# A change to a kernel

A Trainium2 kernel in Tile. Each change is traced through the code before it is run; then its result is given, and at the end why.

## The inputs

From the reference program:

~~~python
kernel_name = 'mk_conv_preact_d4_conv_nchw192_7a8d68'
~~~

The reference program's inputs, by name, type and shape:

~~~text
x: float32 [16, 192, 32, 32]
L0_conv_ln_w: float32 [192]
L0_conv_ln_b: float32 [192]
L0_conv_w_up: float32 [192, 768]
L0_conv_b_up: float32 [768]
L0_conv_conv_k: float32 [384, 4]
L0_conv_conv_b: float32 [384]
L0_conv_w_q: float32 [384, 384]
L0_conv_w_k: float32 [384, 384]
L0_conv_w_i: float32 [1152, 12]
L0_conv_b_i: float32 [12]
L0_conv_w_f: float32 [1152, 12]
L0_conv_b_f: float32 [12]
L0_conv_skip: float32 [384]
L0_conv_mh_w: float32 [384]
L0_conv_mh_b: float32 [384]
L0_conv_w_down: float32 [384, 192]
L0_conv_b_down: float32 [192]
L0_conv_w_lin: float32 [192, 192]
L0_conv_b_lin: float32 [192]
L0_conv_conv2_w: float32 [192, 192, 3, 3]
L0_conv_conv2_b: float32 [192]
L0_conv_bn_g: float32 [192]
L0_conv_bn_b: float32 [192]
L1_conv_preproj_w: float32 [6, 32]
L1_conv_preproj_b: float32 [6]
L1_conv_enc_w: float32 [2, 6, 3]
L1_conv_q_w: float32 [2, 6, 3]
L1_conv_k_w: float32 [2, 6, 3]
L1_conv_q_proj_w: float32 [4, 6]
L1_conv_q_proj_b: float32 [4]
L1_conv_k_proj_w: float32 [4, 6]
L1_conv_k_proj_b: float32 [4]
L1_conv_ln_gamma: float32 [4]
L1_conv_ln_beta: float32 [4]
L1_conv_raw_tau: float32 []
L1_conv_attn_gate: float32 []
L2_conv_w_off: float32 [18, 192, 3, 3]
L2_conv_b_off: float32 [18]
L2_conv_w_def: float32 [192, 1, 3, 3]
L3_conv_w_in: float32 [510, 192, 1, 1]
L3_conv_w_dw: float32 [1020, 1, 3, 3]
L3_conv_fft_w: float32 [510, 1, 1, 2, 2]
L3_conv_w_out: float32 [192, 510, 1, 1]
~~~

## The kernel

This version passes the check below. Parts that the changes do not touch are left out, as marked.

~~~python
import math
from contextlib import ExitStack
from types import SimpleNamespace
import numpy as np
import concourse.bass as bass
import concourse.tile as tile
from concourse import mybir
F32 = mybir.dt.float32
I32 = mybir.dt.int32
BF16 = mybir.dt.bfloat16
AF = mybir.ActivationFunctionType
ALU = mybir.AluOpType
AX = mybir.AxisListType
PSUM = bass.MemoryType.PSUM
ACT = {mybir.EngineType.Activation}
DRAM = bass.MemoryType.DRAM
HW = 1024
HS = 512
def groupstats(nc, pool, mm, cn, x):
    st = pool.tile([96, 2, 2, 6], F32, tag="gnst", name="gnst")
    mv = pool.tile([96, 2, 2], F32, tag="gnmv", name="gnmv")
    for k in range(2):
# ... lines 23 to 29 left out
    gm = pool.tile([96, 2], F32, tag="gngm", name="gngm")
    nc.vector.tensor_copy(gm, pg[:96, 0:2])
    dd = pool.tile([96, 2], F32, tag="gndd", name="gndd")
# ... lines 33 to 39 left out
    rs = pool.tile([96, 2], F32, tag="gnrs", name="gnrs")
    nc.scalar.activation(rs, pv[:96, 0:2], AF.Ln, bias=cn.eps5[:96])
    nc.scalar.activation(rs, rs, AF.Exp, scale=-0.5)
    return gm, rs
def groupnorm(nc, pool, mm, cn, x, out):
    gm, rs = yield from groupstats(nc, pool, mm, cn, x)
    nm = pool.tile([96, 2], F32, tag="gnnm", name="gnnm")
    nc.vector.scalar_tensor_tensor(nm, gm, -1.0, rs, ALU.mult, ALU.mult)
    yield 1.5
    for k in range(2):
        xk = x[k] if len(out[k].shape) == 2 else x[k].rearrange("p (r w) -> p r w", w=32)
        nc.scalar.activation(out[k], xk, AF.Identity, bias=nm[:, k:k + 1], scale=rs[:, k:k + 1])
# ... lines 52 to 54 left out
def const_cols(nc, pool, cn, vals):
    t = pool.tile([128, len(vals)], F32, name="constcols")
    for j, (name, v) in enumerate(vals):
        nc.vector.memset(t[:, j:j + 1], v)
        setattr(cn, name, t[:, j:j + 1])
def load(nc, pool, ap, name, eng=None):
    t = pool.tile(list(ap.shape), F32, name=name)
    (eng or nc.sync).dma_start(t, ap)
    return t
def beside(tc, calls):
    first = calls[0]()
    for call in calls[1:]:
        with tc.high_priority():
            ins = call()
        tc.add_manual_dep(ins.ins, first.ins.name,
                          mybir.DependencyInfo(mybir.DependencyClass.NoSync, mybir.DependencyReason.DATA))
def weave(streams):
    streams = [[s[2] if len(s) > 2 else 0.0, s[1], s[0]] for s in streams]
    while streams:
        s = min(streams, key=lambda s: s[0])
        try:
            s[0] += next(s[2]) / s[1]
        except StopIteration:
            streams.remove(s)
def phase_a(tc, d, ydram, stats, cn, nb):
    nc = tc.nc
    with ExitStack() as ctx:
        wp = ctx.enter_context(tc.tile_pool(name="a_w", bufs=1))
        pp = ctx.enter_context(tc.tile_pool(name="a_ps", bufs=3, space=PSUM))
        slots = {"pconv": ("cv", 1), "pdown": ("dz", 1), "pz": ("dz", 1)}
        slots.update({n: ("ch", 2) for n in ("pvt", "pkt", "pinter", "pdc", "pintra", "ph")})
        def mm(name):
            tag, bufs = slots.get(name, ("mm", 2))
            return pp.tile([128, 512], F32, tag=tag, name=name, bufs=bufs)
        se = pp.tile([128, 2, 2, 256], F32, tag="se", name="se", bufs=1)
        dp = ctx.enter_context(tc.tile_pool(name="a_d", bufs=1, space=DRAM))
        gd = dp.tile([2 * nb, 4, 12, 128], F32, name="gd")
        qp = ctx.enter_context(tc.tile_pool(name="a_q", bufs=1))
        sctx = ctx.enter_context(ExitStack())
        sp = sctx.enter_context(tc.tile_pool(name="a_s", bufs=1))
# ... lines 95 to 97 left out
        wq = wp.tile([128, 3, 384], F32, name="wq")
        nc.sync.dma_start(wq, d["w_q"].rearrange("(k p) n -> p k n", p=128))
        wk = wp.tile([128, 3, 384], F32, name="wk")
        nc.sync.dma_start(wk, d["w_k"].rearrange("(k p) n -> p k n", p=128))
        wqk = sp.tile([128, 6, 44], F32, name="wqk")
        nc.sync.dma_start(wqk, d["w_if"][0:768].rearrange("(k p) n -> p k n", p=128))
        wif = wp.tile([128, 3, 44], F32, name="wif")
        nc.sync.dma_start(wif, d["w_if"][768:1152].rearrange("(k p) n -> p k n", p=128))
        bif = load(nc, wp, d["b_if"], "bif")
        wdown = wp.tile([128, 3, 256], F32, name="wdown")
        nc.sync.dma_start(wdown, d["w_down"].rearrange("(k p) n -> p k n", p=128))
        wlin = load(nc, wp, d["w_lin"], "wlin")
        wc2 = wp.tile([128, 5, 4, 192], F32, name="wc2")
        for j, dx in ((0, 0), (3, 2), (1, 1)):
# ... lines 112 to 114 left out
        exp12 = wp.tile([128, 384], F32, name="exp12")
# ... lines 116 to 118 left out
        ones1 = wp.tile([12, 128], F32, name="ones1")
        nc.vector.memset(ones1, 1.0)
        ones2 = wp.tile([128, 2, 128], F32, name="ones2")
        nc.vector.memset(ones2[:, 0, :], 1.0 / 192.0)
        nc.vector.memset(ones2[:, 1, :], 1.0 / 384.0)
        def c192(n):
            return v192[:, :, V192[n]]
        def c128(n, j):
            o = V128[n] + j
            return v128[:, o:o + 1]
        bup = wp.tile([128, 6], F32, name="bup")
# ... lines 130 to 135 left out
        wup2 = wp.tile([128, 2, 768], F32, name="wup2")
# ... lines 137 to 140 left out
        wqT = sp.tile([128, 3, 384], F32, name="wqT")
        nc.sync.dma_start(wqT, d["w_qT"].rearrange("(k p) n -> p k n", p=128))
        wkT = sp.tile([128, 3, 384], F32, name="wkT")
        nc.sync.dma_start(wkT, d["w_kT"].rearrange("(k p) n -> p k n", p=128))
        wg = wp.tile([128, 3, 44], F32, name="wg")
# ... lines 146 to 160 left out
        p1 = ctx.enter_context(tc.tile_pool(name="a_1", bufs=1))
        p2 = ctx.enter_context(tc.tile_pool(name="a_2", bufs=2))
        def t512(name):
            return p2.tile([128, HS], F32, tag="t512", name=name, bufs=4)
        v33_ = []
        for i in range(2):
            t = p1.tile([128, 12, 33], F32, name=f"v33{i}")
            nc.vector.memset(t[:, :, 32:33], 1.0)
            v33_.append(t)
        w12 = p1.tile([76, 512], F32, name="w12")
        nc.vector.memset(w12, 0.0)
        fc = p1.tile([128, 4], F32, name="fc")
        nc.vector.memset(fc, 0.0)
        qbd = p1.tile([128, 3, 2, 128], F32, name="qbd")
        nc.gpsimd.memset(qbd, 0.0)
        yraw_ = [p1.tile([128, 2, 16, 34], F32, name=f"yraw{i}") for i in range(2)]
        for t in yraw_:
            nc.gpsimd.memset(t, 0.0)
        yt = p1.tile([128, 4, 2, 34, 16], F32, name="yt")
        nc.gpsimd.memset(yt, 0.0)
        bn0 = p1.tile([128, nb, 2, 6], F32, name="bn0")
        bn1 = p1.tile([128, nb, 6], F32, name="bn1")
        cst = p1.tile([128, 3, 132], F32, name="cst")
        SC = 32.0 ** -0.5
        tables = "natural_log_exp_and_others"
        nc.scalar.preload_act_table_set(tables)
        def silu(*aps):
            with tc.manual_schedule(engines=ACT):
                nc.scalar.preload_act_table_set("silu_and_others")
                for ap in aps:
                    nc.scalar.activation(ap, ap, AF.Silu)
                nc.scalar.preload_act_table_set(tables)
        xs = [None] * nb
        prev = SimpleNamespace(xin=None, mc=None)
        def norm192(x):
            st = p2.tile([128, 2, 2, 6], F32, tag="gnst", name="gnst")
            mv = p2.tile([128, 2, 2], F32, tag="gnmv", name="gnmv")
# ... lines 198 to 201 left out
            def groups(name, v):
                p = mm(name)
                for k in range(2):
                    for j in range(2):
                        nc.tensor.matmul(p[:, k:k + 1], g192[:, j, k, :], v[:, j:j + 1],
                                         start=(j == 0), stop=(j == 1))
                return p[:, 0:2]
            gm = p2.tile([128, 2], F32, tag="gngm", name="gngm")
            nc.vector.tensor_copy(gm, groups("pgn", mv[:, :, 0]))
            dd = p2.tile([128, 2], F32, tag="gndd", name="gndd")
# ... lines 212 to 214 left out
            rs = p2.tile([128, 2], F32, tag="gnrs", name="gnrs")
# ... lines 216 to 220 left out
        def both(name, w, c0, x):
            p = [mm(name) for _ in range(2)]
            for i in range(2):
                nc.tensor.matmul(p[i], w[:, 0, c0 + i * 128:c0 + (i + 1) * 128], x[:, 0, :], start=True, stop=False)
            beside(tc, [lambda i=i, r=slice(i * 64, i * 64 + 64): nc.tensor.matmul(
                p[i], w[r, 1, c0 + i * 128:c0 + (i + 1) * 128], x[r, 1, :], start=False, stop=True)
                for i in range(2)])
            return p
        def one(name, w, c0, x):
            p = mm(name)
            for k in range(2):
                nc.tensor.matmul(p, w[:, k, c0:c0 + 128], x[:, k, :], start=(k == 0), stop=(k == 1))
            return p
        def front(n, o):
            b, hf = n // 2, n % 2
            if hf == 0:
                x = p1.tile([128, 2, HW], F32, tag="x", name="x")
# ... lines 238 to 248 left out
            hn = p2.tile([128, 2, HS], F32, tag="hn", name="hn")
# ... lines 250 to 260 left out
            xin = p2.tile([128, 3, 3 + HS], F32, tag="xin", name="xin")
# ... lines 262 to 266 left out
            xa = p2.tile([128, 3, HS], F32, tag="xa", name="xa")
# ... lines 268 to 279 left out
            lin = p2.tile([128, 2, HS], F32, tag="lin", name="lin")
# ... lines 281 to 289 left out
            gt = p1.tile([44, HS], F32, tag="gt", name="gt")
# ... lines 291 to 293 left out
            gi = p1.tile([12, HS], F32, tag="gi", name="gi")
            nc.vector.tensor_copy(gi, gt[32:44, :])
            gf = gt[0:12, :]
            lf = p1.tile([12, HS], F32, tag="lf", name="lf")
# ... lines 298 to 301 left out
            m_ = p1.tile([12, 1 + HS], F32, tag="m", name="m")
# ... lines 303 to 307 left out
            mc = p2.tile([12, 1], F32, tag="mc", name="mc")
# ... lines 309 to 320 left out
            wt = p1.tile([12, 4, 128], F32, tag="lf", name="wt")
# ... lines 322 to 325 left out
            mch = p1.tile([12, 4], F32, tag="mch", name="mch")
# ... lines 327 to 331 left out
            qT = p2.tile([128, 3, HS], F32, tag="qT", name="qT")
            kT = p2.tile([128, 3, HS], F32, tag="kT", name="kT")
            for ct in range(3):
# ... lines 335 to 346 left out
                if ct == 1:
# ... lines 348 to 350 left out
                    wtm = p2.tile([128, 4, 76], F32, tag="wtm", name="wtm")
# ... lines 352 to 356 left out
                    fcb = p2.tile([128, 3, 4], F32, tag="fcb", name="fcb")
# ... lines 358 to 363 left out
        def quotients(c, num, ho):
            cs = slice(c * 128, (c + 1) * 128)
            den = p2.tile([128, 12], F32, tag="den", name="den")
# ... lines 367 to 369 left out
            mu = p2.tile([128, 12], F32, tag="mu", name="mu")
            nc.vector.tensor_reduce(mu, num[:, :, 0:32], AX.X, ALU.add)
            nc.vector.tensor_scalar_mul(mu, mu, 1.0 / 32.0)
            hc = p2.tile([128, 12, 32], F32, tag="hc", name="hc")
# ... lines 374 to 378 left out
            vr = p2.tile([128, 12], F32, tag="vr", name="vr")
# ... lines 380 to 417 left out
        def chunks(n, o):
# ... lines 419 to 422 left out
            for c in range(4):
                cs = slice(c * 128, (c + 1) * 128)
                v33 = v33_[c % 2]
                dm = p2.tile([128, 12, 128], F32, tag="dm", name="dm")
# ... lines 427 to 437 left out
                kw = p1.tile([128, 12, 32], F32, tag="kw", name="kw")
# ... lines 439 to 447 left out
                num = p2.tile([128, 12, 33], F32, tag="num", name="num")
# ... lines 449 to 453 left out
                if not (hf == 1 and c == 3):
# ... lines 455 to 460 left out
                    dc = p1.tile([128, 3, 132], F32, tag="dc", name="dc")
# ... lines 462 to 467 left out
                for ct in range(3):
# ... lines 469 to 474 left out
                    pt = p2.tile([128, 512], F32, tag="pt", name="pt")
# ... lines 476 to 487 left out
                if c == 1:
                    sz = p1.tile([128, 3, HS], F32, tag="sz", name="sz")
# ... lines 490 to 496 left out
            late.todo = output(n, o, last, sz)
        def conv(b):
            taps = [(0, 0), (0, 1), (0, 2), (1, 0), (1, 2)]
            assert late.made == b + 1
            for m in range(2):
                rows = 32 if m == 0 else 16
                n = rows * 16
                if m == 0:
                    yo = [t512("yo") for _ in range(2)]
                else:
                    both = t512("yo")
                    yo = [both[:, 0:n], both[:, n:2 * n]]
                for j in (1, 2, 0, 3):
                    pc = mm("pconv")[:, 0:n]
                    for i, (part, dy) in enumerate(taps):
                        if m == 0:
                            nc.tensor.matmul(pc, wc2[:, i, j, 0:128], yt[:, j, part, dy:dy + 32, :],
                                             start=(i == 0), stop=(i == 4))
                        else:
                            beside(tc, [lambda hf=hf: nc.tensor.matmul(
                                pc[hf * 64:hf * 64 + 64], wc2[:, i, j, 128:192],
                                yt[:, j, part, hf * 16 + dy:hf * 16 + dy + 16, :],
                                start=(i == 0), stop=(i == 4)) for hf in range(2)])
                    if j == 1:
                        c1 = t512("c1")[:, 0:n]
                        nc.scalar.activation(c1, pc, AF.Identity, bias=c192("conv2_b")[:, m:m + 1])
                    elif j == 2:
                        nc.vector.tensor_tensor(yo[0], c1, pc, ALU.add)
                        nc.vector.tensor_tensor(yo[1], c1, pc, ALU.subtract)
                    else:
                        o_ = yo[0 if j == 0 else 1]
                        nc.vector.tensor_tensor(o_, o_, pc, ALU.add if j == 0 else ALU.subtract)
                    yield 4.4 if m == 0 else 2.6
                if m == 0:
                    for i in range(2):
                        nc.vector.bn_stats(bn0[:, b, i, :], yo[i])
                        nc.sync.dma_start(ydram[b, 0:128, i, :], yo[i])
                else:
                    nc.vector.bn_stats(bn1[:, b, :], both)
                    for hf in range(2):
                        nc.sync.dma_start(ydram[b, 128:192, :, hf * 256:hf * 256 + 256],
                                          both[hf * 64:hf * 64 + 64].rearrange("p (i n) -> p i n", i=2))
            late.convolved = b + 1
            yield 1.0
        late = SimpleNamespace(todo=[7.2], made=0, convolved=0)
        os_ = [SimpleNamespace() for _ in range(2 * nb)]
        def fronts():
            for n in range(2 * nb):
                yield from front(n, os_[n])
        def recurrences():
            for n in range(2 * nb):
                yield from chunks(n, os_[n])
            yield 3.0
            yield from late.todo
        def convolutions():
            for b in range(nb):
                yield from conv(b)
# ... lines 554 to 558 left out
RV = {"preproj_b": (0, 6), "gamma": (6, 4), "beta": (10, 4), "raw_tau": (14, 1), "gate": (15, 1), "ang": (16, 108)}
def angle_sin(nc, pool, out, v, n, name):
    vi = pool.tile([64, n], I32, name=name + "_i")
    vf = pool.tile([64, n], F32, name=name + "_f")
    nc.vector.tensor_copy(vi, v)
    nc.vector.tensor_copy(vf, vi)
    r = pool.tile([64, n], F32, name=name + "_r")
# ... lines 566 to 573 left out
def circuits(nc, d, cn, p1, p2):
    coef = p2.tile([64, 6, 36], F32, name="q_coef")
    gp, gq, gr, gu, nq, nr = (coef[:, i, :] for i in range(6))
    def gates():
        ang = p1.tile([64, 108], F32, name="ang")
        o, n = RV["ang"]
        nc.sync.dma_start(ang, d["rowvec"][0:1, o:o + n].partition_broadcast(64).rearrange("q o n -> q (o n)"))
        s = p1.tile([64, 108], F32, name="q_s")
        c = p1.tile([64, 108], F32, name="q_c")
        v = p1.tile([64, 108], F32, name="q_v")
        nc.vector.tensor_scalar_mul(v, ang, 0.25 / math.pi)
        angle_sin(nc, p1, s, v, 108, "qs")
        v2 = p1.tile([64, 108], F32, name="q_v2")
# ... lines 587 to 590 left out
        sx, sy, sz = (sv[:, :, a] for a in range(3))
        cx, cy, cz = (cv[:, :, a] for a in range(3))
        def prod(a, b_, name):
            t = p1.tile([64, 36], F32, name=name)
            nc.vector.tensor_mul(t, a, b_)
            return t
# ... lines 597 to 614 left out
    def fresh(tag="q_st"):
        return p2.tile([64, 3, 64], F32, tag=tag, name="qst", bufs=2)
    def gate(st, i, g):
        hi, lo = 1 << i, 32 >> i
        sc_ = slice(g, g + 1)
        def half(x, b_, comp):
            w = x.rearrange("p c (h b l) -> p (c h) b l", h=hi, b=2)
            return w[:, comp * hi:(comp + 2) * hi, b_, :]
        new = fresh()
        tmp = p2.tile([64, 2, 64], F32, tag="q_tmp", name="qtmp", bufs=1)
# ... lines 625 to 638 left out
        new = fresh()
        if j == i + 1:
            def part(x, c_, t_):
                return x.rearrange("p k (h c t l) -> p (k h) c t l", h=1 << i, c=2, t=2)[:, :, c_, t_, :]
            def keep(x):
                return x.rearrange("p k (h c m) -> p (k h) c m", h=1 << i, c=2)[:, :, 0, :]
        else:
            def part(x, c_, t_):
                return x.rearrange("p k (t m c) -> p k t m c", t=2, c=2)[:, :, t_, :, c_]
            def keep(x):
                return x.rearrange("p k (m c) -> p (k m) c", c=2)[:, :, 0]
# ... lines 650 to 653 left out
    def pqc(st, which):
        for dpt in range(2):
            for i in range(6):
                st = gate(st, i, which * 12 + dpt * 6 + i)
                yield 1.0
            for i in range(6):
                st = cnot(st, i, (i + 1) % 6)
                if i % 2:
                    yield 0.5
        return st
    def states():
        st = fresh()
        nc.vector.memset(st, 0.0)
        nc.vector.tensor_copy(st[:, 1, :], cn.ident[0:64, 0:64])
        enc = yield from pqc(st, 0)
        ekeep = p2.tile([64, 3, 64], F32, name="q_enc")
        nc.vector.tensor_copy(ekeep, enc)
        for w in range(2):
            st = yield from pqc(ekeep, 1 + w)
            for r in range(2):
                nc.vector.tensor_copy(cn.lqk[r * 64:r * 64 + 64, w, :], st[:, 1:3, :].rearrange("p c l -> p (c l)"))
            yield 1.0
    gates()
    return states()
def phase_b(tc, d, out, ydram, stats, cn, nb):
    nc = tc.nc
    with ExitStack() as ctx:
        wp = ctx.enter_context(tc.tile_pool(name="b_w", bufs=1))
        p1 = ctx.enter_context(tc.tile_pool(name="b_1", bufs=1))
        p2 = ctx.enter_context(tc.tile_pool(name="b_2", bufs=2))
        dp = ctx.enter_context(tc.tile_pool(name="b_d", bufs=1, space=DRAM))
        pp = ctx.enter_context(tc.tile_pool(name="b_ps", bufs=2, space=PSUM))
        def big(name):
            return pp.tile([128, 1024], F32, tag="big", name=name, bufs=2)
        def mm(name):
            return pp.tile([128, 512], F32, tag="mm", name=name, bufs=2)
        def mmb(name):
            return pp.tile([128, 1024], BF16, tag="mm", name=name, bufs=2)
        def ps(tag):
            return pp.tile([128, 512], F32, tag=tag, name=tag, bufs=1)
        def sb(tag, bufs, n=HW):
            return lambda name: p2.tile([128, n], F32, tag=tag, name=name, bufs=bufs)
        v4, e4, u4 = sb("v4", 5), sb("e4", 3), sb("u4", 3)
        u8 = sb("u8", 2, 2048)
        psit, xp, u384 = sb("psit", 2, HS), sb("xp", 2, HS), sb("u384", 2, 384)
        def pairs(name):
            return p2.tile([128, 2, 192], F32, tag=name, name=name, bufs={"acc": 3, "xt": 2}[name])
        def xtile(name):
            return p2.tile([96, 2, HW], F32, tag="x", name=name, bufs=2)
        v96 = load(nc, wp, d["v96"], "v96b")
        preproj = load(nc, wp, d["preproj"], "preproj")
        rv = wp.tile([128, 16], F32, name="rv")
        nc.sync.dma_start(rv, d["rowvec"][0:1, 0:16].partition_broadcast(128).rearrange("q o n -> q (o n)"))
        def row(n):
            o, m = RV[n]
            return rv[:, o:o + m]
        zsgn = load(nc, wp, d["zsgn"], "zsgn")
        projT = load(nc, wp, d["projT"], "projT")
        woff = wp.tile([96, 2, 9, 32], F32, name="woff")
        nc.sync.dma_start(woff, d["w_off"].rearrange("(k p) t n -> p k t n", p=96))
        wdef = wp.tile([128, 9, 192], F32, name="wdef")
        nc.sync.dma_start(wdef.rearrange("p t c -> p (t c)"),
                          d["w_def"].partition_broadcast(128).rearrange("q o n -> q (o n)"))
        gridb = wp.tile([128, 8, 18], F32, name="gridb")
        nc.sync.dma_start(gridb.rearrange("p t c -> p (t c)"), d["grid"])
        boff = wp.tile([128, 18], F32, name="boff")
        nc.sync.dma_start(boff, d["b_off"].partition_broadcast(128).rearrange("q n o -> q (n o)"))
        nc.vector.tensor_tensor(gridb, gridb, boff.unsqueeze(1).to_broadcast([128, 8, 18]), ALU.add)
        wdw = wp.tile([128, 24, 4], F32, name="wdw")
        nc.sync.dma_start(wdw[:, :, 0:3], d["w_dw"].rearrange("p (n x) -> p n x", x=3))
        nc.vector.tensor_copy(wdw[:, :, 3], wdw[:, :, 2])
        wa, wb, wc, wd = (wdw[:, :, i] for i in range(4))
        nc.vector.tensor_add(wc, wa, wd)
        nc.vector.tensor_add(wb, wb, wc)
        nc.vector.scalar_tensor_tensor(wc, wc, -2.0, wb, ALU.mult, ALU.add)
        wout = wp.tile([128, 2, 2, 192], F32, name="wout")
        nc.sync.dma_start(wout, d["w_out"])
        win = wp.tile([96, 2, 512], F32, name="win")
        nc.sync.dma_start(win, d["w_in"].rearrange("(k p) a n -> p k (a n)", p=96))
        fft = wp.tile([128, 4, 2, 2], F32, name="fft")
# ... lines 734 to 736 left out
        for w in range(2):
            nc.tensor.matmul(pa[:, w * 4:w * 4 + 4], zsgn, projT[:, w, :], start=True, stop=True)
        amat = wp.tile([128, 2, 52], F32, name="amat")
        nc.vector.memset(amat, 0.0)
        nc.vector.tensor_copy(amat[:, :, 20:24], pa[:, 0:8].rearrange("p (a b) -> p a b", a=2))
        projb = load(nc, wp, d["projb"], "projb")
        tw = wp.tile([128, 8], F32, name="tauw")
        raw = row("raw_tau")
        nc.vector.scalar_tensor_tensor(tw[:, 0:1], raw, -1.0, raw, ALU.mult, ALU.min)
        nc.scalar.activation(tw[:, 1:2], tw[:, 0:1], AF.Exp)
        nc.vector.tensor_scalar_add(tw[:, 2:3], tw[:, 1:2], 1.0)
        nc.scalar.activation(tw[:, 3:4], tw[:, 2:3], AF.Ln)
        nc.vector.tensor_scalar(tw[:, 4:5], tw[:, 2:3], -1.0, 1e-30, ALU.add, ALU.max)
        nc.vector.reciprocal(tw[:, 4:5], tw[:, 4:5])
        nc.vector.tensor_mul(tw[:, 3:4], tw[:, 3:4], tw[:, 4:5])
# ... lines 752 to 756 left out
        rtau = wp.tile([128, 2], F32, name="rtau")
        nc.vector.reciprocal(rtau[:, 0:1], tw[:, 3:4])
        nc.vector.tensor_scalar_mul(rtau[:, 1:2], rtau[:, 0:1], -1.0)
        nc.vector.tensor_scalar_mul(rtau[:, 0:1], rtau[:, 0:1], 2.0)
        bnst = v4("bnst")[:96, 0:2 * nb * 12].rearrange("p (k b h s) -> p k b h s", k=2, b=nb, h=2)
        nc.sync.dma_start(bnst, stats.rearrange("(k p) b h s -> p k b h s", p=96))
        bn = wp.tile([96, 2, 2], F32, name="bnmv")
        bsc = wp.tile([96, 2], F32, name="bnsc")
        bsh = wp.tile([96, 2], F32, name="bnsh")
# ... lines 766 to 768 left out
        nc.scalar.activation(bsc, bsc, AF.Exp, scale=-0.5)
# ... lines 770 to 772 left out
        xpad = p1.tile([96, 2, 34, 34], F32, name="xpad")
        nc.gpsimd.memset(xpad, 0.0)
        pad = p1.tile([128, 2, 4, 34 * 16], F32, name="pad")
        nc.gpsimd.memset(pad, 0.0)
        vo = [p1.tile([128, 8, 96], F32, name=f"vo{i}") for i in range(2)]
        for t in vo:
            nc.vector.memset(t[:, :, 32:64], 1.0)
        qp, kp, kdp = (p1.tile([128, n, 128], BF16, name=name) for name, n in (("qp", 8), ("kp", 8), ("kdp", 4)))
        kt_, qt_ = ([p1.tile([128, HW], BF16, name=f"{name}{i}") for i in range(2)] for name in ("kt", "qt"))
        kd = p1.tile([128, HS], BF16, name="kd")
# ... lines 783 to 786 left out
        identb = wp.tile([128, 128], BF16, name="identb")
# ... lines 788 to 791 left out
        for i in range(2):
            t = dp.tile([1156, 768], F32, name=f"xg{i}")
# ... lines 794 to 796 left out
        xnd = dp.tile([nb, 192, HW], F32, name="xnd")
        mxd = dp.tile([nb * 3, 2, 3, 8 * 128], BF16, name="mxd")
        x1d, x2d, x3d = (dp.tile([nb, 192, HW], F32, name=f"x{i}d") for i in range(1, 4))
        def rows(ap):
            return ap.rearrange("p (r w) -> p r w", w=32)
        left = [SimpleNamespace() for _ in range(nb)]
        done = [nb] + [0] * 5
        g = SimpleNamespace(**locals())
        def stream(i, work):
            for b in range(nb):
                assert done[i] > b
                yield from work(g, b, left[b])
                done[i + 1] = b + 1
# ... lines 810 to 812 left out
def vectors(g, b, left):
    nc, cn, p1, p2, d = g.nc, g.cn, g.p1, g.p2, g.d
    big, mm, v4, row = g.big, g.mm, g.v4, g.row
# ... lines 816 to 841 left out
    mu = p1.tile([128, 48], F32, tag="xqm", name="xqm")
# ... lines 843 to 847 left out
    sd = p1.tile([128, 48], F32, tag="xqd", name="xqd")
    nc.vector.tensor_reduce(sd, sq, AX.X, ALU.add)
    nc.vector.tensor_scalar(sd, sd, 1.0 / 5.0, 1e-30, ALU.mult, ALU.max)
    nc.scalar.activation(sd, sd, AF.Ln)
    nc.scalar.activation(sd, sd, AF.Exp, scale=0.5)
    nc.vector.tensor_scalar_add(sd, sd, 1e-6)
    nc.vector.reciprocal(sd, sd)
# ... lines 855 to 857 left out
    with g.tc.manual_schedule(engines=ACT):
        nc.scalar.preload_act_table_set("silu_and_others")
        nc.scalar.activation(xq, xq, AF.Tanh)
        nc.vector.scalar_tensor_tensor(sq, xq, -1.0, xq, ALU.mult, ALU.max)
        nc.scalar.activation(csv[:, :, 1], xq.rearrange("p n q -> p (n q)"), AF.Sin, scale=math.pi / 2)
        nc.scalar.activation(csv[:, :, 0], sq.rearrange("p n q -> p (n q)"), AF.Sin, scale=-math.pi / 2,
                             bias=cn.hpi)
        nc.scalar.preload_act_table_set("natural_log_exp_and_others")
# ... lines 866 to 874 left out
    zr = p1.tile([128, HS], F32, tag="zr", name="zr")
    k8v = k8.rearrange("p (t h) g a -> p t h g a", h=6)
    def products(pr):
        psi = v4("psi").rearrange("p (t h a b) -> p t h a b", t=8, h=2, a=8)
        for hh in range(2):
            nc.vector.tensor_tensor(psi[:, :, hh],
                                    k8v[:, :, pr * 2 + hh, 0, :].unsqueeze(3).to_broadcast([128, 8, 8, 8]),
                                    k8v[:, :, pr * 2 + hh, 1, :].unsqueeze(2).to_broadcast([128, 8, 8, 8]), ALU.mult)
        return psi.rearrange("p t h a b -> p t (h a b)")
    psi = products(0)
    yield 2.0
    for pr in range(3):
        ps = []
        for hf in range(2):
            pt = mm("ppsi")
            for j in range(4):
                nc.tensor.transpose(pt[:, j * 128:(j + 1) * 128], psi[:, hf * 4 + j, :], cn.ident)
            ps.append(g.psit("psiT"))
            nc.scalar.activation(ps[hf], pt, AF.Identity)
            yield 2.0
        prob = {}
        for w in range(2):
            for hf in range(2):
                pc = big("pcirc")
                beside(g.tc, [lambda hh=hh, r=slice(hh * 64, hh * 64 + 64): nc.tensor.matmul(
                    pc[:, hh * HS:(hh + 1) * HS], cn.lqk[r, w, :], ps[hf][r, :], start=True, stop=True)
                    for hh in range(2)])
                prob[w, hf] = v4("prob")
                nc.scalar.activation(prob[w, hf], pc, AF.Square)
                yield 2.0
        pz = mm("pz")
        for hh in range(2):
            o = 20 - (pr * 2 + hh) * 4
            beside(g.tc, [lambda w=w, hf=hf, q=(w * 2 + hf) * 32: nc.tensor.matmul(
                pz[q:q + 32, :], g.amat[:, w, o:o + 32], prob[w, hf][:, hh * HS:(hh + 1) * HS],
                start=(hh == 0), stop=(hh == 1)) for w in range(2) for hf in range(2)])
        yield 3.0
        if pr == 0:
            nc.scalar.activation(zr, pz, AF.Identity, bias=g.projb)
        else:
            nc.vector.tensor_tensor(zr, zr, pz, ALU.add)
        if pr < 2:
            psi = products(pr + 1)
        yield 2.0
    pzt = mm("pzt")
    for j in range(4):
        nc.tensor.transpose(pzt[:, j * 128:(j + 1) * 128], zr[:, j * 128:(j + 1) * 128], cn.ident)
    qk = p1.tile([128, 8, 2, 6, 4], F32, tag="qk", name="qk")
    for w in range(2):
        nc.scalar.activation(qk.rearrange("p (f j) w h d -> p f j w (h d)", f=2)[:, :, :, w, :],
                             pzt.rearrange("p (j w f c) -> p w f j c", j=4, w=2, f=2)[:, w, :, :, 0:24], AF.Identity)
    qf = qk.rearrange("p t w h d -> p (t w h) d")
    m4 = p1.tile([128, 96], F32, tag="m4", name="m4")
    nc.vector.tensor_reduce(m4, qf, AX.X, ALU.add)
# ... lines 929 to 932 left out
    nc.vector.tensor_reduce(m4, s4, AX.X, ALU.add)
    nc.scalar.activation(m4, m4, AF.Ln, scale=0.25, bias=cn.eps5)
    nc.scalar.activation(m4, m4, AF.Exp, scale=-0.5)
    nc.vector.tensor_tensor(qf, qf, m4.unsqueeze(2).to_broadcast([128, 96, 4]), ALU.mult)
    nc.vector.tensor_tensor(qf, qf, row("gamma").unsqueeze(1).to_broadcast([128, 96, 4]), ALU.mult)
    nc.vector.tensor_tensor(qf, qf, row("beta").unsqueeze(1).to_broadcast([128, 96, 4]), ALU.add)
    kn = t2[:, 0:192].rearrange("p (t h d) -> p t h d", t=8, h=6)
    nc.vector.tensor_mul(kn, qk[:, :, 1], qk[:, :, 1])
    kr = p1.tile([128, 8, 6], F32, tag="kr", name="kr")
    nc.vector.tensor_reduce(kr, kn, AX.X, ALU.add)
    aug = t2[:, 384:864].rearrange("p (t h c) -> p t h c", t=8, h=6)
    nc.vector.tensor_copy(aug[:, :, :, 0:4], qk[:, :, 0])
    nc.vector.memset(aug[:, :, :, 4], 1.0)
    nc.vector.tensor_scalar_mul(aug[:, :, :, 5:9], qk[:, :, 1], g.rtau[:, 0:1])
    nc.vector.tensor_scalar_mul(aug[:, :, :, 9], kr, g.rtau[:, 1:2])
    nc.vector.tensor_sub(t2[:, 864:984].rearrange("p (t h c) -> p t h c", t=4, h=6), aug[:, 4:8, :, 5:10],
                         aug[:, 0:4, :, 5:10])
    left.parts = p2.tile([128, 3, 600], BF16, tag="parts", name="parts")
    thirds(nc.vector, t2[:, 384:984], [left.parts[:, i, :] for i in range(3)])
    yield 4.0
def thirds(eng, x, parts):
    for i, part in enumerate(parts):
        eng.tensor_copy(part, x)
        if i < 2:
            eng.tensor_sub(x, x, part)
def attention(g):
    nc, cn, p2 = g.nc, g.cn, g.p2
    big, e4, row, left = g.big, g.e4, g.row, g.left
    pairs = [(b, pr) for b in range(g.nb) for pr in range(3)]
    def rows_of(src, dst):
        n = src.shape[1]
        pt = g.mmb("paug")[:, 0:n * 128]
        for j in range(n):
            nc.tensor.transpose(pt[:, j * 128:(j + 1) * 128], src[:, j, :], g.identb)
        nc.scalar.activation(dst, pt, AF.Identity)
    def largest(i):
# ... lines 969 to 997 left out
        mx = p2.tile([128, 2, 8], F32, tag="mx", name="mx")
# ... lines 999 to 1018 left out
        mr = p2.tile([16, 128], F32, tag="mr", name="mr", bufs=1)
        nc.scalar.activation(mr, pm[:16, 0:128], AF.Identity, scale=-1.0)
        mp = p2.tile([16, 3, 128], BF16, tag="mp", name="mp", bufs=1)
# ... lines 1022 to 1028 left out
    def values(i):
        b, pr = pairs[i]
        kT, qT, vo = g.kt_[i % 2], g.qt_[i % 2], g.vo[i % 2]
        for hf in range(2):
            s = slice(hf * HS, (hf + 1) * HS)
            po = []
            def weigh(tt, pe, po=po):
                if tt == 0:
                    po.append(g.ps("pav"))
                beside(g.tc, [lambda hh=hh: nc.tensor.matmul(
                    po[0][hh * 64:hh * 64 + 64], vo[:, tt, hh * 32:hh * 32 + 64],
                    pe[:, hh * HS:(hh + 1) * HS], start=(tt == 0), stop=(tt == 7)) for hh in range(2)])
# ... lines 1041 to 1057 left out
            pc = p2.tile([128, HS], F32, tag="pavc", name="pavc", bufs=1)
            rd = p2.tile([128, HS], F32, tag="rd", name="rd", bufs=1)
            parts = [(slice(0, 32), slice(32, 64)), (slice(96, 128), slice(64, 96))]
            def sums(last=last, weigh=weigh, po=po, pc=pc, rd=rd):
                weigh(*last)
                nc.scalar.activation(pc, po[0], AF.Identity)
                for num, den in parts:
                    nc.scalar.activation(rd[num, :], pc[den], AF.Ln)
                    nc.scalar.activation(rd[num, :], rd[num, :], AF.Exp, scale=-1.0)
# ... lines 1067 to 1095 left out
def offsets(g):
    for b in range(g.nb):
        assert g.done[2] > b and g.done[3] + 2 > b
        spent = 0.0
        for cost in layer2_offsets(g, b, g.left[b]):
            spent += cost
            yield cost
        g.done[5] = b + 1
        while spent < 140.0:
            spent += 1.0
            yield 1.0
def gathers(g):
    late = SimpleNamespace(tail=iter(()))
    for b in range(g.nb):
        assert g.done[5] > b
        yield from layer2_gathers(g, b, g.left[b], late)
    yield from late.tail
def layer2_offsets(g, b, left):
    nc, cn, p1, p2, mm = g.nc, g.cn, g.p1, g.p2, g.mm
# ... lines 1115 to 1121 left out
    def differences(t):
        o = t * 128
        df = p2.tile([96, 2, 418], F32, tag="df3", name="df3")
        dx, dy, dd = df[:, :, 0:162], df[:, :, 162:290], df[:, :, 290:418]
        m, n = min(162, 1155 - o), min(128, 1122 - o)
        if m < 162:
            nc.gpsimd.memset(df[:, :, 0:290], 0.0)
        nc.gpsimd.tensor_sub(dx[:, :, 0:m], flat[:, :, o + 1:o + 1 + m], flat[:, :, o:o + m])
        nc.gpsimd.tensor_sub(dy[:, :, 0:n], flat[:, :, o + 34:o + 34 + n], flat[:, :, o:o + n])
        nc.gpsimd.tensor_sub(dd, dx[:, :, 34:162], dx[:, :, 0:128])
        return dx, dy, dd
# ... lines 1133 to 1136 left out
        dx, dy, dd = ready
# ... lines 1138 to 1148 left out
    po = mm("poffc")
    for t in range(9):
        dy, dx = t // 3, t % 3
# ... lines 1152 to 1164 left out
    pos = p1.tile([128, n], F32, tag="pos", name="pos")
# ... lines 1166 to 1170 left out
    fi = p1.tile([128, n], I32, tag="fi", name="fi")
    nc.vector.tensor_copy(fi, pos)
    fl = p1.tile([128, n], F32, tag="fl", name="fl")
    nc.vector.tensor_copy(fl, fi)
    t1 = p1.tile([128, n], F32, tag="fi", name="t1")
# ... lines 1176 to 1179 left out
    iv = p1.tile([128, n // 2], F32, tag="iv", name="iv")
    nc.vector.scalar_tensor_tensor(iv, flv[:, :, 0], 34.0, flv[:, :, 1], ALU.mult, ALU.add)
    ix = p2.tile([128, n // 2], I32, tag="ix", name="ix")
    nc.vector.tensor_scalar_add(ix, iv, 35.0)
    w2 = p2.tile([128, 2, n // 2], F32, tag="w2", name="w2")
    nc.vector.tensor_copy(w2, pos.rearrange("p (n c) -> p c n", c=2))
    left.ix, left.w2 = ix, w2
    yield 6.0
def layer2_gathers(g, b, left, late):
    nc, cn, p2, mm = g.nc, g.cn, g.p2, g.mm
    xg, ix, w2 = g.xg[b % 2], left.ix, left.w2
    taps = [(block, t) for block in range(4) for t in range(9)]
    def read(n):
        block, t = taps[n]
        part = []
        for j in range(2):
            c = (block * 2 + j) * 9 + t
            gt = p2.tile([128, 768], F32, tag="gt", name="gt", bufs=6)
            nc.gpsimd.indirect_dma_start(out=gt, out_offset=None, in_=xg,
                                         in_offset=bass.IndirectOffsetOnAxis(ap=ix[:, c:c + 1], axis=0))
            part.append((j, gt, c))
        return part
    def tail(block, po):
        df = g.u384("df")
        nc.scalar.activation(df, po[:, 0:384], AF.Identity)
# ... lines 1205 to 1224 left out
        for j, gt, c in part:
            nc.vector.scalar_tensor_tensor(gt[:, 0:384], gt[:, 384:768], w2[:, 1, c:c + 1], gt[:, 0:384],
                                           ALU.mult, ALU.add)
        for j, gt, c in part:
# ... lines 1229 to 1238 left out
def layer3(g, b, left):
    nc, cn, p2 = g.nc, g.cn, g.p2
    mm, u8, u4 = g.mm, g.u8, g.u4
# ... lines 1242 to 1252 left out
    for j in range(2):
        rv_ = sv[j].rearrange("p (k y r w) -> p (k y) r w", k=2, r=2, w=16)
        for i, op in enumerate((ALU.add, ALU.subtract)):
            nc.vector.tensor_tensor(hd[:, i, j, :, :].rearrange("p k (y w) -> p (k y) w", w=16),
                                    rv_[:, :, 0, :], rv_[:, :, 1, :], op)
    yield 7.0
    gm, rs = yield from stats
    nm = p2.tile([96, 2], F32, tag="gnnm", name="gnnm")
    nc.vector.scalar_tensor_tensor(nm, gm, -4.0, rs, ALU.mult, ALU.mult)
    hf_ = hdt.rearrange("p (f k n) -> p f k n", f=4, k=2)
    for k in range(2):
        nc.scalar.activation(hf_[:, 0, k, :], hf_[:, 0, k, :], AF.Identity, bias=nm[:, k:k + 1], scale=rs[:, k:k + 1])
        nc.scalar.activation(hf_[:, 1:4, k, :], hf_[:, 1:4, k, :], AF.Copy, scale=rs[:, k:k + 1])
    yield 2.0
    ge, hev = [], [None, None]
    def rows_in(gt):
        for ab in range(2):
            ph = g.big("phad").rearrange("p (i j n) -> p i j n", i=2, j=2)
            for f in range(4):
                for k in range(2):
                    nc.tensor.matmul(ph[:, f // 2, f % 2, :], g.win[:, k, ab * 256 + gt * 128:ab * 256 + gt * 128 + 128],
                                     hd[:, f // 2, f % 2, k, :], start=(k == 0), stop=(k == 1))
                if f % 2:
                    yield 1.0
            low = [g.u384("low")[:, 0:256] for j in range(2)]
            for j in range(2):
                nc.scalar.activation(low[j], ph[:, 1, j, :], AF.Copy, scale=g.fft[:, 2 + j, ab, gt:gt + 1])
            yield 2.0
            for j in range(2):
                dst = g.pad[:, ab, j, 16:528].rearrange("p (y r w) -> p r y w", r=2, w=16)
                for r, op in enumerate((ALU.add, ALU.subtract)):
                    nc.vector.scalar_tensor_tensor(dst[:, r], ph[:, 0, j, :].rearrange("p (y w) -> p y w", w=16),
                                                   g.fft[:, j, ab, gt:gt + 1], low[j].rearrange("p (y w) -> p y w", w=16),
                                                   ALU.mult, op)
            yield 0.5
    def planes():
        oe = [u4("oe") for ab in range(2)]
        col = lambda ap: ap.rearrange("p (y w) -> p y w", w=16)
        for o, op in enumerate((ALU.subtract, ALU.add)):
            for ab in range(2):
                nc.vector.tensor_tensor(oe[ab][:, o * HS:(o + 1) * HS], g.pad[:, ab, 0, 16:528], g.pad[:, ab, 1, 16:528], op)
        for o in range(2):
            for ab in range(2):
                v = col(oe[ab][:, o * HS:(o + 1) * HS])
                dst = col(g.pad[:, ab, 2 + o, 16:528])
                if o == 0:
                    nc.vector.tensor_sub(dst[:, :, 1:16], v[:, :, 0:15], v[:, :, 1:16])
                    nc.scalar.activation(dst[:, :, 0:1], v[:, :, 0:1], AF.Copy, scale=-1.0)
                else:
                    nc.vector.tensor_sub(dst[:, :, 0:15], v[:, :, 1:16], v[:, :, 0:15])
                    nc.scalar.activation(dst[:, :, 15:16], v[:, :, 15:16], AF.Copy, scale=-1.0)
    for gt in range(2):
        ge.append(u8("gelu").rearrange("p (e s) -> p e s", e=2))
        yield from rows_in(gt)
        planes()
        yield 4.0
        for eo in range(2):
            dv = [u4("dc") for ab in range(2)]
            def step(ab, v, dy, out, add, act=False):
                o = ((ab * 2 + gt) * 2 + eo) * 3 + dy
                src, w = g.pad[:, ab, v, dy * 16:dy * 16 + HS], g.wdw[:, o, (1, 2, 0, 3)[v]:(1, 2, 0, 3)[v] + 1]
                if act:
                    nc.scalar.activation(out, src, AF.Copy, scale=w)
                else:
                    nc.vector.scalar_tensor_tensor(out, src, w, add, ALU.mult, ALU.add)
            half = [[dv[ab][:, c * HS:(c + 1) * HS] for c in range(2)] for ab in range(2)]
            for dy in range(3):
                for v in range(2):
                    for ab in range(2):
                        step(ab, v, dy, half[ab][v], half[ab][v], act=(dy == 0))
                if dy:
                    yield 3.6
            for dy in range(3):
                if dy == 0:
                    for ab in range(2):
                        nc.vector.tensor_sub(half[ab][1], half[ab][0], half[ab][1])
                    for ab in range(2):
                        nc.vector.scalar_tensor_tensor(half[ab][0], half[ab][0], 2.0, half[ab][1],
                                                       ALU.mult, ALU.subtract)
                for c in range(2):
                    for ab in range(2):
                        step(ab, 2 + c, dy, half[ab][c], half[ab][c])
                yield 3.6 if dy else 7.2
            with g.tc.manual_schedule(engines=ACT):
                nc.scalar.activation(ge[gt][:, eo, :], dv[0], AF.Gelu)
                nc.scalar.preload_act_table_set("natural_log_exp_and_others")
            nc.vector.tensor_mul(ge[gt][:, eo, :], ge[gt][:, eo, :], dv[1])
    def total(m, s, po):
        xo = g.xp("xo")[:96]
        nc.sync.dma_start(xo, g.x3d[b, m * 96:m * 96 + 96, s])
        xc = xo.rearrange("p (n c) -> p c n", c=2)
        nc.vector.tensor_add(xc, xc, po[:96].rearrange("p (c n) -> p c n", c=2))
        nc.sync.dma_start(g.out[b, m * 96:m * 96 + 96, s], xo)
    for m in range(2):
        for hf in range(2):
            po = mm("pout")
            for i in range(4):
                nc.tensor.matmul(po[:96], g.wout[:, i // 2, i % 2, m * 96:(m + 1) * 96],
                                 ge[i // 2][:, i % 2, :].rearrange("p (c n) -> p c n", c=2)[:, :, hf * 256:hf * 256 + 256],
                                 start=(i == 0), stop=(i == 3))
            yield 1.5
            total(m, slice(hf * HS, (hf + 1) * HS), po)
            yield 0.5
def network(tc, d, out, nb):
    nc = tc.nc
    with ExitStack() as ctx:
        cp = ctx.enter_context(tc.tile_pool(name="c_1", bufs=1))
        dp = ctx.enter_context(tc.tile_pool(name="c_d", bufs=1, space=DRAM))
        cn = SimpleNamespace()
        cn.ident = load(nc, cp, d["ident"], "ident")
        cn.g6 = load(nc, cp, d["g6"], "g6")
        const_cols(nc, cp, cn, [("eps5", 1e-5), ("one", 1.0), ("lnsc", -0.5 * math.log(32.0)), ("hpi", math.pi / 2)])
        cn.lqk = cp.tile([128, 2, 128], F32, name="lqk")
        ydram = dp.tile([nb, 192, 2, HS], F32, name="ydram")
        stats = dp.tile([192, nb, 2, 6], F32, name="stats")
        phase_a(tc, d, ydram, stats, cn, nb)
        phase_b(tc, d, out, ydram, stats, cn, nb)
def pack(inp):
# ... lines 1371 to 1375 left out
    nb = f["x"].shape[0]
    a = {"x": f["x"].reshape(nb, 192, 1024)}
    last = np.r_[0:192, 128:192]
    def parts(v):
        v = v[last]
        return v.reshape(2, 128, *v.shape[1:]).swapaxes(0, 1)
# ... lines 1382 to 1384 left out
    def c128(v):
        return v.reshape(-1, 128).T
# ... lines 1387 to 1416 left out
    pb[:, :, 0:24] = np.tile(np.stack([L1["q_proj_b"], L1["k_proj_b"]])[:, None], (1, 2, 6))
# ... lines 1418 to 1460 left out
def kernel(**inputs):
    import concourse.bacc as bacc
    from concourse.bass_utils import run_bass_kernel_spmd
    arrays = pack(inputs)
    nb = arrays["x"].shape[0]
    nc = bacc.Bacc("TRN2", target_bir_lowering=False, num_devices=1)
    d = {k: nc.dram_tensor(k + "_in", v.shape, F32, kind="ExternalInput").ap() for k, v in arrays.items()}
    out = nc.dram_tensor("out", [nb, 192, HW], F32, kind="ExternalOutput").ap()
    with tile.TileContext(nc) as tc:
        network(tc, d, out, nb)
    r = run_bass_kernel_spmd(nc, [{k + "_in": v for k, v in arrays.items()}], core_ids=[0])
    return r.results[0]["out"].reshape(nb, 192, 32, 32)
~~~

## The check

Each version is built for the chip and then run in the instruction-level simulator with its race detector on. The run must end, and the outputs must be finite and agree with the reference within bounds. A version can fail by a data race, a semaphore race, a deadlock, NaN or inf, wrong values, a read of memory that it has not written, or a refusal by the build. The simulator fills memory that was never written with NaN and refuses most reads of bytes that still belong to an earlier tile. Tile gives a tile its slot at its first write; tiles of one tag take their slots in the order in which the code first writes them, while other ready work may be reordered; a deadlock over slots is found when the kernel is built. The race detector takes semaphore waits and drains, with what follows from them, as order. Queue order serves between TensorE's matmuls and transposes, except in the row-tile case below; on another engine it does not order a compute instruction's write after an earlier compute instruction's read, whatever the distance. It also counts as data races, when nothing orders them, two engines on one PSUM bank and 32-partition quadrant, reads included; two matmuls from different row tiles of one tiling mode into one bank and quadrant; and two Pool instructions in which different Q7 cores both read or both write the same 16 partitions, the cores being counted from each operand's start partition. A wait on an engine's compute instruction covers its earlier compute instructions. Most reads of SBUF or PSUM bytes last written under another tensor's name are refused, padding included.

## Change 1, to the kernel above

~~~diff
--- before.py
+++ after.py
@@ -722,6 +722,15 @@
         wdw = wp.tile([128, 24, 4], F32, name="wdw")
         nc.sync.dma_start(wdw[:, :, 0:3], d["w_dw"].rearrange("p (n x) -> p n x", x=3))
         nc.vector.tensor_copy(wdw[:, :, 3], wdw[:, :, 2])
+        wraw = wp.tile([128, 24, 3], F32, name="wraw")
+        nc.vector.tensor_copy(wraw, wdw[:, :, 0:3])
+        dtaps = {}
+        for gt, eo in ((0, 0),):
+            t = wp.tile([128, 9, 128], F32, name=f"dtap{gt}{eo}")
+            dtaps[gt, eo] = [t[:, i, :] for i in range(9)]
+            for i in range(9):
+                nc.scalar.activation(t[:, i, :], cn.ident, AF.Copy,
+                                     scale=wraw[:, ((2 + gt) * 2 + eo) * 3 + i // 3, i % 3:i % 3 + 1])
         wa, wb, wc, wd = (wdw[:, :, i] for i in range(4))
         nc.vector.tensor_add(wc, wa, wd)
         nc.vector.tensor_add(wb, wb, wc)
@@ -1285,8 +1294,30 @@
                                                    g.fft[:, j, ab, gt:gt + 1], low[j].rearrange("p (y w) -> p y w", w=16),
                                                    ALU.mult, op)
             yield 0.5
+    last = b >= g.nb - 2
+    if b == g.nb - 2:
+        new = [(gt, eo) for gt, eo in ((0, 0), (0, 1), (1, 0), (1, 1)) if (gt, eo) not in g.dtaps]
+        room = [t[:, i * 128:i * 128 + 128] for t in [g.v4("dtap") for _ in range((len(new) * 9 + 7) // 8)]
+                for i in range(8)]
+        for i, (gt, eo) in enumerate(new):
+            g.dtaps[gt, eo] = room[i * 9:i * 9 + 9]
+            for j, t in enumerate(g.dtaps[gt, eo]):
+                nc.scalar.activation(t, cn.ident, AF.Copy,
+                                     scale=g.wraw[:, ((2 + gt) * 2 + eo) * 3 + j // 3, j % 3:j % 3 + 1])
+    def conv(oe, gt, eo, c, out):
+        po = mm("pdc")
+        col = lambda ap: ap.rearrange("p (y w) -> p y w", w=16)
+        pix, odd, even = col(po), col(oe[:, 0:HS]), col(oe[:, HS:2 * HS])
+        src = ((odd, -1), (even, 0), (odd, 0)) if c == 0 else ((even, 0), (odd, 0), (even, 1))
+        order = sorted(((dy, dx) for dy in range(3) for dx in range(3)), key=lambda t: t != (1, 1))
+        for n, (dy, dx) in enumerate(order):
+            v, sx = src[dx]
+            y0, y1, x0, x1 = max(0, 1 - dy), min(32, 33 - dy), max(0, -sx), min(16, 16 - sx)
+            nc.tensor.matmul(pix[:, y0:y1, x0:x1], g.dtaps[gt, eo][dy * 3 + dx],
+                             v[:, y0 + dy - 1:y1 + dy - 1, x0 + sx:x1 + sx], start=(n == 0), stop=(n == 8))
+        nc.scalar.activation(out, po, AF.Identity)
     def planes():
-        oe = [u4("oe") for ab in range(2)]
+        oe = [g.e4("oe") if last else u4("oe") for ab in range(2)]
         col = lambda ap: ap.rearrange("p (y w) -> p y w", w=16)
         for o, op in enumerate((ALU.subtract, ALU.add)):
             for ab in range(2):
@@ -1301,10 +1332,11 @@
                 else:
                     nc.vector.tensor_sub(dst[:, :, 0:15], v[:, :, 1:16], v[:, :, 0:15])
                     nc.scalar.activation(dst[:, :, 15:16], v[:, :, 15:16], AF.Copy, scale=-1.0)
+        return oe
     for gt in range(2):
         ge.append(u8("gelu").rearrange("p (e s) -> p e s", e=2))
         yield from rows_in(gt)
-        planes()
+        oe = planes()
         yield 4.0
         for eo in range(2):
             dv = [u4("dc") for ab in range(2)]
@@ -1316,21 +1348,25 @@
                 else:
                     nc.vector.scalar_tensor_tensor(out, src, w, add, ALU.mult, ALU.add)
             half = [[dv[ab][:, c * HS:(c + 1) * HS] for c in range(2)] for ab in range(2)]
+            onpe = (gt, eo) in (((0, 0), (0, 1), (1, 0), (1, 1)) if last else ((0, 0),))
+            abs_ = range(1) if onpe else range(2)
             for dy in range(3):
+                if onpe and dy:
+                    conv(oe[1], gt, eo, dy - 1, half[1][dy - 1])
                 for v in range(2):
-                    for ab in range(2):
+                    for ab in abs_:
                         step(ab, v, dy, half[ab][v], half[ab][v], act=(dy == 0))
                 if dy:
                     yield 3.6
             for dy in range(3):
                 if dy == 0:
-                    for ab in range(2):
+                    for ab in abs_:
                         nc.vector.tensor_sub(half[ab][1], half[ab][0], half[ab][1])
-                    for ab in range(2):
+                    for ab in abs_:
                         nc.vector.scalar_tensor_tensor(half[ab][0], half[ab][0], 2.0, half[ab][1],
                                                        ALU.mult, ALU.subtract)
                 for c in range(2):
-                    for ab in range(2):
+                    for ab in abs_:
                         step(ab, 2 + c, dy, half[ab][c], half[ab][c])
                 yield 3.6 if dy else 7.2
             with g.tc.manual_schedule(engines=ACT):
~~~

### Trace

1. The diff in order.
   - Hunk 1 (phase_b): `wraw` [128,24,3], a copy of the raw taps. `dtap00` [128,9,128] in pool `b_w` is written by ScalarE from `cn.ident`. A dict `dtaps` is added.
   - Hunk 2 (layer3): `last`. At `b == nb-2`, four tiles of tag v4 hold 27 more diagonals. `conv` uses an `mm` PSUM tile `pdc`. `oe` moves to tag e4 when `last`.
   - Hunk 3: `planes()` returns `oe`.
   - Hunk 4: `onpe` selects the matmul path for ab=1, and `abs_` shrinks the vector loops.

2. Who writes `wraw`, and with what? `wdw[:, :, 0:3]` comes from the DMA, and column 3 is a copy of column 2. `tensor_copy(wraw, wdw[:, :, 0:3])` is traced before `tensor_add(wc, wa, wd)` overwrites column 2 and `tensor_add(wb, wb, wc)` overwrites column 1. Tile records the write-after-read, so `wraw` holds g0, g1, g2.

3. Is each diagonal legal and right? The call is `activation(t[:, i, :], cn.ident, AF.Copy, scale=wraw[:, r, k:k+1])`. The scale is [128,1] and fp32, and output and input are [128,128] in SBUF. It gives ident[p,m]*w[p]. TensorE computes lhsT.T @ rhs, so out[m] = w[m]*rhs[m]. The row index `((2 + gt) * 2 + eo) * 3 + i // 3` equals the vector form `((ab*2+gt)*2+eo)*3+dy` at ab=1. The largest is (3*2+1)*3+2 = 23, inside 24. The column is dx.

4. Do names reach layer3? `g = SimpleNamespace(**locals())` is built after hunk 1, so `g.wraw`, `g.dtaps` and `g.e4` exist. The dict is mutable, so the entries added at nb-2 are seen at nb-1. Pair (0,0) is always present. Pairs (0,1), (1,0) and (1,1) take matmuls only when `last`, after the block at nb-2 filled them. With nb=1 the block would be skipped and a lookup would fail, but the alternating `xg[b % 2]` and per-batch pipeline point to a larger batch.

5. `room` count: 27 diagonals, (27+7)//8 = 4 tiles, 32 pieces. i=0 takes 0..8, i=1 takes 9..17, i=2 takes 18..26. Each piece is 128 of 1024 columns. The last tile has three written pieces, and only those are read.

6. Which plane is odd? The first `oe` half is pad0 - pad1 and the second is pad0 + pad1. Transformed taps: wb = g0+g1+g2 and wc = g1-g0-g2. After the combination half0 gains pad2*g0 and half1 gains pad3*g2. Pad2 at x is v[x-1]-v[x], which fits d0-d2 with v odd. Pad3 is v[x+1]-v[x], which fits d3-d1 with v even. So the first half is odd and the second even, as `odd, even` in `conv` states.

7. Tap sources. The even output needs odd[x-1], even[x], odd[x]; `c == 0` lists `(odd, -1), (even, 0), (odd, 0)`. The odd output needs even[x], odd[x], even[x+1]; the other tuple is exactly that. The vector path's algebra gives y0 = m1+m2+m3 with pad0=(even+odd)/2 and pad1=(even-odd)/2, hence the same sum with no extra factor. `conv(oe[1], ..., dy - 1, half[1][dy - 1])` writes c=0 at dy=1 and c=1 at dy=2, matching `half[ab][c]`.

8. Bounds by hand. First trip (1,1): y 0:32, x 0:16, all 512 columns, start=True. Trip (0,0) with c=0: y 1:32, x 1:16, source rows 0:31, columns 0:15. Last trip (2,2) with c=1: y 0:31, x 0:15, source rows 1:32, columns 1:16. Omitted borders are the zero padding. Nothing leaves the half.

9. Could accumulation go wrong on partial outputs? The Trainium skill's PSUM page says the first matmul with the clear flag resets the bank's bits and later ones add where the bit is set. The first trip sets all 512 columns, so every strided write adds. One fp32 bank is filled, no second group opens in it, and K=128 leaves one row tile. The ScalarE evacuation depends on the matmuls through Tile.

10. Is all of dv[1] written before the multiply? With `onpe`, half[1][0] and half[1][1] are each written once by `conv`, [128,512] each. No vector step reads ab=1, because each such loop runs over `abs_`. `tensor_mul(..., dv[1])` follows. Both halves are covered.

11. Slots of u4 (3) in a non-last batch: oe0, oe1, dv0, dv1. oe0 has its last reader in planes, so it frees. oe1 lives until the second `conv`. dv0 takes the third slot and dv1 takes oe0's. Three are live, and no reader of oe1 waits on dv beyond those two. For (0,1), oe1 is free. It fits.

12. Slots of mm (2): `pdc` is filled and evacuated with no yield between. Its inputs are oe and the diagonals, and its target half[1] lies in dv1, which step 11 gives a slot. Thus a `pdc` can always drain.

13. Slots of e4 (3) when `last`: two held by oe, one left for attention of nb-1 if it still runs. `weigh` of an exponential is an independent TensorE instruction, and Tile may run it while the next exponential waits for its slot. The printed part shows no pair needed together; parts of attention are left out.

14. Slots of v4 (5): four are held by diagonals to the end. vectors needs four `prob` at once, so a vectors call traced after the block would be stuck. When layer3(nb-2) starts, its gathers are done, and offsets spends at least 140 units after attention of that batch. vectors(nb-1) feeds attention's next pairs, so it very likely lies behind. The weave rates are left out, and so are possible other v4 users; no printed line places one after the block.

15. Space: `dtap00` adds 4608 B per partition and `wraw` 288 B, 4896 B in all. Several tiles of phase_b are left out, so a total against about 208 KiB cannot be formed. Printed pools are large, and this stays a residual risk of refusal.

16. Neighbours on ScalarE: Copy and Identity are filler in every table set, so activity around the Gelu and Sin blocks needs no table. No removed line carried a wait by hand. fp32 diagonals keep the values within rounding.

17. Weighing: arithmetic, indices, coverage and PSUM flags close. The riskiest new access is the set of v4 diagonals held through two batches. It closes by batch order, as the last vectors call precedes layer3(nb-2) in the pipeline, with space behind it as the second doubt. The forecast is a pass.

Verdict before the run: it passes the check (chance of passing: 75 in 100).

### Result

The version was refused by the build.

~~~text
ValueError: Not enough space for pool "b_2" with 133.6875 kb per partition, max_allocated=0 in MemoryType.SB. There was 130.0625 kb per partition left
  Pool allocated at kernel.py:683
  line 1506, in kernel: network(tc, d, out, nb)
  line 1394, in network: with ExitStack() as ctx:
~~~

## Trying a fix

Step 15 left this as a residual risk. Pool `b_2` asks for 133.6875 KiB, and 130.0625 are left: 3.625 KiB, or 3712 B, short. The change gives no tag of `b_2` a larger size, so without the 4896 B of `dtap00` and `wraw` 1184 B would be spare. `wraw` fits there; `dtap00` does not. One repair is storage for nine diagonals without new bytes; `ge[0]` is idle until the first Gelu.

~~~diff
--- before.py
+++ after.py
@@ -726,10 +726,4 @@
         nc.vector.tensor_copy(wraw, wdw[:, :, 0:3])
         dtaps = {}
-        for gt, eo in ((0, 0),):
-            t = wp.tile([128, 9, 128], F32, name=f"dtap{gt}{eo}")
-            dtaps[gt, eo] = [t[:, i, :] for i in range(9)]
-            for i in range(9):
-                nc.scalar.activation(t[:, i, :], cn.ident, AF.Copy,
-                                     scale=wraw[:, ((2 + gt) * 2 + eo) * 3 + i // 3, i % 3:i % 3 + 1])
         wa, wb, wc, wd = (wdw[:, :, i] for i in range(4))
         nc.vector.tensor_add(wc, wa, wd)
@@ -1297,5 +1291,5 @@
     last = b >= g.nb - 2
     if b == g.nb - 2:
-        new = [(gt, eo) for gt, eo in ((0, 0), (0, 1), (1, 0), (1, 1)) if (gt, eo) not in g.dtaps]
+        new = [(0, 1), (1, 0), (1, 1)]
         room = [t[:, i * 128:i * 128 + 128] for t in [g.v4("dtap") for _ in range((len(new) * 9 + 7) // 8)]
                 for i in range(8)]
@@ -1335,7 +1329,12 @@
         return oe
     for gt in range(2):
-        ge.append(u8("gelu").rearrange("p (e s) -> p e s", e=2))
+        gel = u8("gelu")
+        ge.append(gel.rearrange("p (e s) -> p e s", e=2))
         yield from rows_in(gt)
         oe = planes()
+        if gt == 0:
+            g.dtaps[0, 0] = [gel[:, j * 128:j * 128 + 128] for j in range(9)]
+            for j, t in enumerate(g.dtaps[0, 0]):
+                nc.scalar.activation(t, cn.ident, AF.Copy, scale=g.wraw[:, 12 + j // 3, j % 3:j % 3 + 1])
         yield 4.0
         for eo in range(2):
~~~

Removing 4608 B leaves 134.5625 KiB for 133.6875. Nine diagonals take 1152 of the 2048 columns of `gel`; row 12 is pair (0, 0). Both Gelu writes overlap them, so Tile makes those writes wait for the matmuls. `ge[0]` takes its slot slightly earlier, still before `ge[1]`. `new` stays at 27 diagonals in four v4 tiles. The main doubt is a slot deadlock on v4 or e4 that the refusal hid. Chance of passing: 70 in 100.

The patched version passed the check.

The run confirms that the smaller total fits and that no slot deadlock on `v4` or `e4` lay behind the refusal; the patched version was not run on a chip. The patch cures the fault and keeps pair (0, 0) on TensorE in each batch. It gives up building those nine diagonals once: ScalarE rebuilds them per batch, and the Gelu writes now wait for the matmuls that read them. No hunk was tested alone.

## Why change 1 failed

The rule that decides the case comes from the message: all SBUF pools open together must fit in one partition's budget, and the build checks this when it places `b_2`. The Trainium skill's SBUF page gives about 208 KiB usable per partition. Before the change nothing but that small spare protected these lines. Borrowing a tile whose bytes `b_2` already counts adds nothing to the total.

On a chip. The build refuses this version, so no program exists and nothing reaches a chip.

The trace in hindsight. Step 15 went wrong: "a total against about 208 KiB cannot be formed". It had the right growth, and a full total indeed cannot be formed from the printed lines, but a lower bound above the limit settles the question, and the step tried none. Printed tiles alone exceed the limit:
- `b_2`: about 136384 B (v4 20480, gt 18432, u8 16384, x 16384, e4 and u4 12288 each, and the rest)
- `b_1`: about 53696 B, with `pad` 17408 and `xpad` 9248
- `b_w`: about 23184 B with the new tiles
- `ident` and `lqk`: 1536 B

The sum is 214800 B against about 208 KiB, about 2,000 B over before the tiles left out of the sum; without the change's growth these tiles fit. The sum counts the tags of `xtile` and `pairs`, whose calls are left out, and takes `n` as 144, because `ix` has `n // 2` columns and is read up to column 71. Step 17 then ranked space as a "second doubt" and named the v4 diagonals as the riskiest access.

Step 14 closed its slot question on "very likely", and step 13 rested on the printed part alone; step 17 then stated the batch order as settled. The patched version keeps those `e4` and `v4` uses and met no deadlock.

To carry over. When a change adds bytes to any SBUF pool of a nearly full kernel, sum the printed tiles, once per tag at its largest tile, times their buffers, over all pools open together, as a lower bound against about 208 KiB, even if some tiles are left out. A sum above the limit shows a refusal; one below it does not show that the pools fit.
